# A change to a kernel

A Trainium2 kernel in raw Bass. Each change is traced through the code before it is run; then its result is given, and at the end why.

## The inputs

From the reference program:

~~~python
kernel_name = 'mk_adaln_d2_jaxref_r8_a43de1'
~~~

The reference program's inputs, by name, type and shape:

~~~text
L0_attn_x: float32 [8, 256, 256]
L0_attn_w_qkv: float32 [256, 6144]
L0_attn_w_out: float32 [2048, 256]
L0_ffn_lut: float32 [16]
L0_ffn_gate_idx: int32 [688, 256]
L0_ffn_up_idx: int32 [688, 256]
L0_ffn_down_idx: int32 [256, 688]
L0_c: float32 [8, 256]
L0_wmod: float32 [256, 1536]
L1_attn_Wqkv: float32 [256, 768]
L1_attn_Wproj: float32 [256, 256]
L1_attn_lambda_q1: float32 [8]
L1_attn_lambda_k1: float32 [8]
L1_attn_lambda_q2: float32 [8]
L1_attn_lambda_k2: float32 [8]
L1_ffn_gate_w: float32 [8, 256]
L1_ffn_w1: float32 [8, 352, 256]
L1_ffn_w2: float32 [8, 256, 176]
L1_c: float32 [8, 256]
L1_wmod: float32 [256, 1536]
~~~

## The kernel

This version passes the check below. Parts that the changes do not touch are left out, as marked.

~~~python
from contextlib import ExitStack
import concourse.bass as bass
from concourse import mybir
F32 = mybir.dt.float32
F32R = mybir.dt.float32r
I32 = mybir.dt.int32
ALU = mybir.AluOpType
ACT = mybir.ActivationFunctionType
AX = mybir.AxisListType.X
P = 128
B, T, C = 8, 256, 256
CC = C // P
TT = T // P
H0, D0 = 16, 128
SCALE0 = D0 ** -0.5
LUT, INTER = 16, 688
FK = -(-INTER // P)
FP = FK * P
H1, D1 = 16, 8
SCALE1 = D1 ** -0.5
# ... lines 21 to 23 left out
EI = E1 * I1
EK = EI // P
NARROW_AT = {0: (1, 0), 2: (1, 1), 4: (2, 0), 6: (2, 1), 8: (3, 0), 10: (3, 1)}
DIFF_AT = 7
PREP_AT = 10
STEPS = 4 * B
OFF = 8
PIECE = 1024
RING = 3
NEG = -(2.0 ** 100)
FLAT_B = 2 * CC * FP + FK * C
PART = -(-FLAT_B // (B - 1) // 4) * 4
NB = -(-FLAT_B // PIECE)
NGU = -(-2 * CC * EI // PIECE)
def repeat(ap, axis, n):
    ap = ap.unsqueeze(axis)
    shape = list(ap.shape)
    shape[axis] = n
    return ap.broadcast_to(shape)
def last_user(k, slots, chunks):
    return k - slots if k >= slots else max(j for j in range(chunks) if j % slots == k % slots) - chunks
def program(nc, x_in, c_t0, c_t1, wmod0, wmod1, wqkv0, wout0, lut_b, ffn_idx, w_c, w_vp, lam_v, gatew, w_gu, w_d, out,
            phases=4):
    ctx = ExitStack()
    with ctx:
# ... lines 49 to 51 left out
        def sem(name, events=1, head=0):
            made = ctx.enter_context(nc.semaphore(name))
            per[name], ahead[name] = events, head
            names[id(made)] = name
            return made
        def at(s, step, n=0):
            name = names[id(s)]
            return step * per[name] + (n + 1 + ahead[name])
        names = {}
        bank = [ctx.enter_context(nc.psum_tensor(f"bank{i}", [P, 512], F32)) for i in range(8)]
        tr_ps, y_ps = bank[6], bank[7]
# ... lines 63 to 66 left out
        raw = sb("raw", [P, RING, PIECE])
# ... lines 68 to 83 left out
        work = sb("work", [P, 2048])
# ... lines 85 to 108 left out
        euler = sb("euler", [P, TT, E1])
        r_l = sb("r_l", [P, TT, E1])
        r_e = sb("r_e", [P, TT, E1])
# ... lines 112 to 114 left out
        W = sb("W", [P, 32768], F32R)
# ... lines 116 to 118 left out
        pt = sb("pt", [P, 2, 2, TT, T], F32R)
# ... lines 120 to 127 left out
        WB = W[:, 0:2 * FLAT_B].rearrange("p (l n) -> p l n", l=2)
# ... lines 129 to 132 left out
        WC = W[:, C0:C0 + 8192].rearrange("p (l m c n) -> p l m c n", l=2, m=4, c=CC)
        WVP = W[:, C0 + 8192:C0 + 10240].rearrange("p (l n) -> p l n", l=2)
# ... lines 135 to 137 left out
        WGU = W[:, G0:G0 + 4 * CC * EI].rearrange("p (l n) -> p l n", l=2)
        WG1 = WGU[:, :, 0:CC * EI].rearrange("p l (c n) -> p l c n", c=CC)
        WU1 = WGU[:, :, CC * EI:2 * CC * EI].rearrange("p l (c n) -> p l c n", c=CC)
        WDD = W[:, 0:2 * EK * C].rearrange("p (l n) -> p l n", l=2)
        WD1 = WDD.rearrange("p l (k n) -> p l k n", k=EK)
        sel = W[0:E1, G0 + 4 * CC * EI:G0 + 4 * CC * EI + EI]
        gur = pt
        def gu_slot(k, part):
            return pt[:, k % 2, part, k // 2 % 2, :]
        sg = work[:, 0:512].rearrange("p (s n) -> p s n", s=2)
        guf = work[:, 512:1024].rearrange("p (s n) -> p s n", s=2)
        def gated(k):
            return work[:, (512, 768, 1536, 1792)[k % 4]:][:, 0:T]
        pc = work[:, 0:1536].rearrange("p (s m n) -> p s m n", s=2, m=2)
        v1 = work[:, 1536:2048].rearrange("p (t n) -> p t n", t=TT)
        ptf = raw[:, 2, 0:768].rearrange("p (s n) -> p s n", s=2)
# ... lines 154 to 160 stand in the diff
        comb_r = qk[0:E1, 0, :, 0, :]
        s_const = sem("s_const")
        s_pool = sem("s_pool")
        raw_in = [sem(f"raw_in{i}") for i in range(RING)]
# ... lines 165 to 196 left out
        def piece(kind, g):
# ... lines 198 to 201 left out
            return cols(wqkv0, "qkv".index(kind) * H0 * D0 + 512 * g, 512)
# ... lines 203 to 209 left out
        def slot(n):
            return raw[:, n % RING, :].rearrange("p (c n) -> p c n", c=4 if pieces[n][0] == "o" else CC)
        flat = raw[:, :, :].rearrange("p s n -> p (s n)")
        idx = flat[:, 0:PART].bitcast(I32)
# ... lines 214 to 219 stand in the diff
                return WO[:, part, 4 * g:4 * (g + 1), :]
            if kind == "v":
                return WV[:, part, :, 512 * g:512 * (g + 1)]
            return WQK[:, part, :, "qk".index(kind), 512 * g:512 * (g + 1)]
        qk_full, qk_hi, qk_lo = sem("qk_full", H0), sem("qk_hi", H0), sem("qk_lo", H0, OFF)
        s_full, s_max, s_exp = sem("s_full", H0), sem("s_max", H0), sem("s_exp", H0, OFF)
        s_rden, s_norm = sem("s_rden", H0), sem("s_norm", H0)
        pt_full, pt_hi, pt_lo = sem("pt_full", H0), sem("pt_hi", H0), sem("pt_lo", H0, OFF)
        o_full, o_hi, o_lo = sem("o_full", H0), sem("o_hi", H0), sem("o_lo", H0, OFF)
# ... lines 229 to 235 stand in the diff
        entry = sem("entry", LUT, OFF)
        pchain = sem("pchain", LUT - 1, OFF)
        pchain2 = sem("pchain2")
        dec_out_1 = sem("dec_out_1")
        bc_hi = sem("bc_hi")
        wc_ok, wd_ok, lam_ok, lam_exp, lane_ok = (sem(n) for n in ("wc_ok", "wd_ok", "lam_ok", "lam_exp", "lane_ok"))
        gu_full, gu_silu, gu_mul = sem("gu_full", FK), sem("gu_silu", FK), sem("gu_mul", FK, OFF)
        gu_hi, gu_lo, down_done = sem("gu_hi", FK), sem("gu_lo", FK, OFF), sem("down_done", FK, OFF)
        eg_full, eg_silu, eg_up, eg_mul = (
            sem("eg_full", EK), sem("eg_silu", EK), sem("eg_up", EK, OFF), sem("eg_mul", EK, OFF))
        eg_hi, eg_lo, edown = sem("eg_hi", EK), sem("eg_lo", EK, OFF), sem("edown", EK, OFF)
        bc_full = sem("bc_full", EK, OFF)
        lg_full, lg_max, lg_sub, lg_exp, cb_ok, cbt_full, cb_hi, cb_lo = (
            sem("lg_full"), sem("lg_max"), sem("lg_sub"), sem("lg_exp"), sem("cb_ok"), sem("cbt_full"), sem("cb_hi"), sem("cb_lo", 1, OFF))
        dr_chain, r_rec = sem("dr_chain", 6), sem("r_rec")
        v1_full, v1_ok = sem("v1_full"), sem("v1_ok", 1, OFF)
        c_full, c_hi, c_ok = sem("c_full", 8), sem("c_hi", 8), sem("c_ok", 8, OFF)
        e_full, e_max, e_exp, e_diff = sem("e_full", H1), sem("e_max", H1), sem("e_exp", H1, OFF), sem("e_diff", H1)
        e_rec, e_rat = sem("e_rec", H1), sem("e_rat", H1)
        t_full, t_ok, av_done = sem("t_full", H1), sem("t_ok", H1, OFF), sem("av_done", H1, OFF)
# ... lines 256 to 258 left out
        def narrow_ps(g, m):
            return tr_ps if (g, m) == (0, 1) else bank[0]
        @block.sync
        def _(sp):
            sp.sem_inc(x_store, 16)
            sp.sem_inc(x_load, 16)
            x9 = x_in.rearrange("(s t p) c -> s p t c", t=TT, p=P)
            sp.dma_start(x_cur[:, :, :], x9[0]).then_inc(x_first, 16)
            for n, (kind, g) in enumerate(pieces):
# ... lines 268 to 273 left out
                sp.dma_start(slot(n), piece(kind, g)).then_inc(raw_in[n % RING], 16)
# ... lines 275 to 277 left out
            for first, last in ((0, min(3, phases) * B), (3 * B, phases * B)):
# ... lines 279 to 281 left out
                with sp.Fori(first, last) as s:
                    sp.wait_ge(x_moved, at(x_moved, s))
                    sp.sem_inc(sp_carrier, 1)
                    dst = x_steps[s + B] if first == 0 else out_steps[s - 3 * B]
                    sp.dma_start(dst, x_out[:, :, :]).then_inc(x_store, 16)
                    sp.dma_start(x_next[:, :, :], x_steps[s + 2]).then_inc(x_load, 16)
                    sp.wait_ge(x_store, at(x_store, s, 15))
                    sp.sem_inc(sp_carrier, 1)
            if phases < 4:
                sp.dma_start(out, x_dram[8 * phases * T:8 * (phases + 1) * T, :]).then_inc(x_first, 16)
                sp.wait_ge(x_first, 48)
            sp.wait_ge(x_load, 16 * 8 * phases + 16)
        @block.gpsimd
        def _(pool):
# ... lines 296 to 303 left out
            pool.sem_inc(pchain, OFF)
            def rstd_stage(s):
                pool.wait_ge(var_ok, at(var_ok, s))
                nc.gpsimd.tensor_tensor(rstd[:, :], ve[:, :], mhalf[:, 0:TT], ALU.pow).then_inc(rstd_ok, 1)
# ... lines 308 to 323 left out
            pool.sem_inc(dec_out_1, 1)
            ffn_parts = ffn_idx.rearrange("p (b n) -> b p n", b=B)
            pool.dma_start(idx, ffn_parts[0]).then_inc(idx_in, 16)
            with pool.Fori(1, B) as b:
                for j in range(1, LUT):
                    pool.wait_ge(entry, at(entry, b - 1, j))
                    if j > 1:
                        pool.sem_inc(p_carrier, 1)
# ... lines 332 to 334 left out
                pool.sem_inc(p_carrier, 1)
                pool.dma_start(ffn_w.rearrange("p (b n) -> b p n", b=B - 1)[b - 1], decoded).then_inc(dec_out, 16)
                pool.dma_start(idx, ffn_parts[b]).then_inc(idx_in, 16)
                pool.wait_ge(dec_out, b * 16)
# ... lines 339 to 402 stand in the diff
                        pool.dma_start(x_early, x_steps[2 * B + b + 1]).then_inc(early_in, 16)
                    if b:
                        pool.wait_ge(d_read, at(d_read, b - 1))
                        nc.gpsimd.tensor_tensor(square[:, :, :], y_t[:, :, :], y_t[:, :, :], ALU.mult
                                                ).then_inc(d_square, 1)
                        pool.wait_ge(rms_in, at(rms_in, b - 1))
                        nc.gpsimd.tensor_tensor(ssum[:, :], ssum[:, :], mhalf[:, :], ALU.pow).then_inc(rms_ok, 1)
                        pool.wait_ge(rms_ok, at(rms_ok, b - 1))
# ... lines 411 to 439 stand in the diff
                    pool.sem_inc(p_carrier, 1)
                    pool.wait_ge(x_store, at(x_store, 2 * B + b + 1, 15))
                    pool.sem_inc(p_carrier, 1)
                    pool.dma_start(x_early, x_steps[3 * B + b + 1]).then_inc(early_in, 16)
                    rstd_stage(b + 3 * B + 1)
                    router(b + 1)
        @block.scalar
        def _(act):
            act.sem_inc(s_exp, OFF)
            act.sem_inc(e_exp, OFF)
            act.sem_inc(t_ok, OFF)
            act.sem_inc(v1_ok, OFF)
            act.sem_inc(y_ev, OFF)
# ... lines 453 to 456 left out
            def split(x):
                n = pieces.index(x)
                act.wait_ge(raw_in[n % RING], 16 * (n // RING + 1))
                act.activation(wa(x, 0), slot(n), ACT.Copy, scale=SCALE0 if x[0] == "q" else 1.0).then_inc(raw_hi, 1)
# ... lines 461 to 467 left out
            def finish(s, y_ps=y_ps, ready=None):
                if ready:
                    done, batch, last_one = ready
                    act.wait_ge(done, at(done, batch, last_one))
# ... lines 472 to 484 left out
            def head_step(b, i, cur=True, prev=True):
                if cur:
                    act.wait_ge(qk_full, at(qk_full, b, i))
                    nc.scalar.activation(qk[:, i % 2, 0].rearrange("p m n -> p (m n)"), bank[i % 2][:, :], ACT.Copy
                                         ).then_inc(qk_hi, 1)
                if cur and i == H0 - 1:
                    prep(b + 1)
                n = i - 3
                if n >= 0 and cur or n < 0 and prev:
                    act.wait_ge(o_full, at(o_full, b, n))
                    act.wait_ge(proj_done, at(proj_done, b, n - 4))
                    nc.scalar.activation(ot[:, n % 4, 0, :], bank[4][:, 0:T], ACT.Copy).then_inc(o_hi, 1)
                n = i - 1
                if n >= 0 and cur or n < 0 and prev:
                    act.wait_ge(s_max, at(s_max, b, n))
                    for t in range(TT):
                        last = nc.scalar.activation(probs[:, n % 2, t, :], bank[2][:, t * T:(t + 1) * T], ACT.Exp,
                                                    bias=nmax[:, n % 2, t:t + 1], accum_out=den[:, n % 2, t:t + 1])
                    last.then_inc(s_exp, 1)
                if cur and i % 2 == 0:
                    act.wait_ge(v_full, at(v_full, b, i // 2))
                    nc.scalar.activation(v[:, i // 4 % 2, 0, i // 2 % 2, :], bank[5][:, :], ACT.Copy).then_inc(v_hi, 1)
                n = i - 2
                if n >= 0 and cur or n < 0 and prev:
                    act.wait_ge(pt_full, at(pt_full, b, n))
                    nc.scalar.activation(pt[:, n % 2, 0].rearrange("p t n -> p (t n)"), bank[3][:, :], ACT.Copy
                                         ).then_inc(pt_hi, 1)
                if i == 3 and prev:
                    finish(b - 1, ready=(proj_done, b - 1, H0 - 1))
            nc.scalar.activation(warm[:, :], mhalf[:, 0:1], ACT.Exp)
            for i in range(H0):
                head_step(0, i, prev=False)
                for x in late_pieces.get(i, []):
                    if x not in mods:
                        split(x)
# ... lines 520 to 532 stand in the diff
                    if k == 4 and cur:
                        prep(b + B + 1, bank[4])
                    if cur:
# ... lines 536 to 539 left out
                    if n >= 0 and cur or n < 0 and prev:
                        act.wait_ge(gu_mul, at(gu_mul, b, n))
                        act.wait_ge(down_done, at(down_done, b, last_user(n % FK, 4, FK) - (n < 0) * FK))
                        nc.scalar.activation(gu_slot(n % FK, 0), guf[:, n % 2, :], ACT.Copy).then_inc(gu_hi, 1)
# ... lines 544 to 550 left out
            if phases > 2:
# ... lines 552 to 556 left out
                def head_step(b, i, cur=True, prev=True, following=True):
                    n = i - 2
                    if n >= 0 and cur or n < 0 and prev:
                        act.wait_ge(t_full, at(t_full, b, n))
                        act.wait_ge(av_done, at(av_done, b, n - 2))
                        nc.scalar.activation(ptf[:, n % 2, :], bank[4][:, 0:384], ACT.Copy).then_inc(t_ok, 1)
                    if i == 2 and cur:
                        act.wait_ge(v1_full, at(v1_full, b))
                        act.wait_ge(av_done, at(av_done, b - 1, H1 - 1))
                        nc.scalar.activation(v1[:, :, :].rearrange("p t n -> p (t n)"), tr_ps[:, :], ACT.Copy
                                             ).then_inc(v1_ok, 1)
                    if cur and i in NARROW_AT:
                        narrow(b, *NARROW_AT[i])
                    if i == 15 and following:
                        narrow(b + 1, 0, 1)
                    if i == PREP_AT + 2 and cur:
                        prep(b + 2 * B + 1)
                    if cur:
                        act.wait_ge(e_max, at(e_max, b, i))
                        for t in range(TT):
                            keys = (t + 1) * P
                            ps = bank[(1, 3)[i % 2] if t else (2, 5)[i % 2]]
                            for m in range(2):
                                last = nc.scalar.activation(pc[:, i % 2, m, t * P:t * P + keys],
                                                            ps[:, m * keys:(m + 1) * keys], ACT.Exp,
                                                            bias=nmax1[:, i % 2, t, m:m + 1],
                                                            accum_out=den1[:, i % 2, t, m:m + 1])
                        last.then_inc(e_exp, 1)
                    if i == DIFF_AT + 2 and prev:
                        finish(b + 2 * B - 1, tr_ps)
                    if i == 13 and following:
# ... lines 588 to 594 stand in the diff
                for i in range(H1):
                    head_step(0, i, prev=False)
                with act.Fori(1, B - 1) as b:
                    for i in range(H1):
                        head_step(b, i)
                for i in range(H1):
                    head_step(B - 1, i, following=False)
                for i in range(DIFF_AT + 4):
                    head_step(B, i, cur=False, following=False)
            if phases > 3:
                def chunk(b, k, cur=True, prev=True):
                    if k == 1 and cur:
                        act.wait_ge(cbt_full, at(cbt_full, b))
                        act.wait_ge(bc_full, at(bc_full, b - 1, EK - 1))
                        nc.scalar.activation(comb_r[:, 0], bank[3][0:E1, 0:T], ACT.Copy).then_inc(cb_hi, 1)
                    if k == 3 and prev:
                        finish(b + 3 * B - 1, ready=(edown, b - 1, EK - 1))
# ... lines 612 to 616 left out
                        nc.scalar.activation(sg[:, k % 2, :], bank[k % 3][:, 0:T], ACT.Silu).then_inc(eg_silu, 1)
                    n = k - 2
                    if n >= 0 and cur or n < 0 and prev:
                        act.wait_ge(eg_mul, at(eg_mul, b, n))
                        act.wait_ge(edown, at(edown, b, last_user(n % EK, 4, EK) - (n < 0) * EK))
                        nc.scalar.activation(gu_slot(n % EK, 0), gated(n % EK), ACT.Copy).then_inc(eg_hi, 1)
                for k in range(EK):
                    chunk(0, k, prev=False)
                with act.Fori(1, B) as b:
                    for k in range(EK):
                        chunk(b, k)
                for k in range(4):
                    chunk(B, k, cur=False)
        @block.vector
        def _(dve):
            seq = [0]
            def link(ins):
                seq[0] += 1
                ins.then_inc(dchain, 1)
                dve.wait_ge(dchain, seq[0])
            for s_ in (qk_lo, pt_lo, o_lo, v_lo, x_moved, d_read, entry, gu_lo, eg_lo, gu_mul, eg_mul, eg_up, c_ok, cb_lo):
                dve.sem_inc(s_, OFF)
            link(nc.vector.memset(mod[:, STEPS:, :], 0.0))
            def table(l):
                dve.wait_ge(mod_ps, 3 * (l + 1))
                part = mod[:, 2 * B * l:2 * B * (l + 1), :]
                src = (bank[0], tr_ps)[l][:, 0:96].rearrange("p (u k b) -> p u b k", u=2, k=6)
# ... lines 644 to 655 left out
            def prep_stats(s, x):
# ... lines 657 to 665 left out
                dve.sem_inc(carrier, 1)
# ... lines 667 to 670 left out
            def prep_apply(s, x, xn=xn):
                if xn is x_out:
                    dve.wait_ge(x_store, at(x_store, s - 2, 15))
                    dve.sem_inc(carrier, 1)
# ... lines 675 to 682 left out
            def prep_low(s, free=None):
                dve.wait_ge(h_hi, at(h_hi, s))
                if free:
                    dve.wait_ge(free[0], at(*free))
                    dve.sem_inc(carrier, 1)
                nc.vector.tensor_copy(h[:, 0], h_f[:, :, :]).then_inc(h_high, 1)
                dve.wait_ge(h_high, at(h_high, s))
                nc.vector.tensor_tensor(h[:, 1], h_f[:, :, :], h[:, 0].bitcast(F32), ALU.subtract).then_inc(h_ok, 1)
# ... lines 691 to 693 left out
            def finish(s, late=False):
                dve.wait_ge(yt_full, at(yt_full, s))
                if late:
                    dve.wait_ge(x_load, at(x_load, s - 1, 15))
                    dve.sem_inc(carrier, 1)
                    dve.wait_ge(x_store, at(x_store, s - 1, 15))
                    dve.sem_inc(carrier, 1)
                nc.vector.tensor_tensor(x_out[:, :, :], x_cur[:, :, :],
                                        tr_ps[:, :].rearrange("p (t n) -> p t n", t=TT), ALU.add).then_inc(dcom2, 1)
                dve.wait_ge(dcom2, at(dcom2, s))
                nc.vector.tensor_copy(x_cur[:, :, :], x_next[:, :, :]).then_inc(x_moved, 1)
            def split(x):
                n = splits.index(x)
                dve.wait_ge(raw_hi, n + 1)
                nc.vector.scalar_tensor_tensor(out=wa(x, 1), in0=slot(pieces.index(x)),
                                               scalar=SCALE0 if x[0] == "q" else 1.0, in1=wa(x, 0).bitcast(F32),
                                               op0=ALU.mult, op1=ALU.subtract).then_inc(raw_used, 1)
# ... lines 711 to 731 left out
            def head_step(b, i, cur=True, prev=True):
                if cur:
                    dve.wait_ge(qk_hi, at(qk_hi, b, i))
                    nc.vector.tensor_tensor(qk[:, i % 2, 1].rearrange("p m n -> p (m n)"), bank[i % 2][:, :],
                                            qk[:, i % 2, 0].rearrange("p m n -> p (m n)").bitcast(F32),
                                            ALU.subtract).then_inc(qk_lo, 1)
# ... lines 738 to 745 left out
                if n >= 0 and cur or n < 0 and prev:
                    dve.wait_ge(o_hi, at(o_hi, b, n))
                    nc.vector.tensor_tensor(ot[:, n % 4, 1, :], bank[4][:, 0:T], ot[:, n % 4, 0, :].bitcast(F32),
                                            ALU.subtract).then_inc(o_lo, 1)
                if cur and prev and 2 <= i < 2 + LUT // 2:
                    if i == 2:
                        dve.wait_ge(idx_in, b * 16)
                        dve.sem_inc(carrier, 1)
                    for j in (2 * i - 4, 2 * i - 3):
                        if j == 0:
                            dve.wait_ge(dec_out_1, b)
                            dve.sem_inc(carrier, 1)
                        if j > 2:
                            dve.wait_ge(pchain, at(pchain, b - 1, j - 3))
                            dve.sem_inc(carrier, 1)
# ... lines 761 to 777 left out
                if n >= 0 and cur or n < 0 and prev:
                    dve.wait_ge(pt_hi, at(pt_hi, b, n))
                    nc.vector.tensor_tensor(pt[:, n % 2, 1].rearrange("p t n -> p (t n)"), bank[3][:, :],
                                            pt[:, n % 2, 0].rearrange("p t n -> p (t n)").bitcast(F32),
                                            ALU.subtract).then_inc(pt_lo, 1)
# ... lines 783 to 791 left out
            for i in range(H0):
                head_step(0, i, prev=False)
# ... lines 794 to 798 left out
            with dve.Fori(1, B) as b:
                for i in range(H0):
# ... lines 801 to 812 stand in the diff
                    if cur:
                        dve.wait_ge(gu_lo, at(gu_lo, b, k - 2))
                        dve.wait_ge(gu_silu, at(gu_silu, b, k))
                        nc.vector.tensor_tensor(guf[:, k % 2, :], sg[:, k % 2, :], bank[k % 4][:, T:2 * T], ALU.mult
                                                ).then_inc(gu_mul, 1)
                    n = k - 1
                    if n >= 0 and cur or n < 0 and prev:
                        dve.wait_ge(gu_hi, at(gu_hi, b, n))
                        nc.vector.tensor_tensor(gu_slot(n % FK, 1), guf[:, n % 2, :],
                                                gu_slot(n % FK, 0).bitcast(F32), ALU.subtract).then_inc(gu_lo, 1)
# ... lines 823 to 826 left out
                    if k == 1 and cur:
                        dve.wait_ge(early_in, at(early_in, b, 15))
                        dve.sem_inc(carrier, 1)
# ... lines 830 to 839 left out
            if phases > 2:
# ... lines 841 to 848 left out
                def output(b, stage):
                    if stage == 0:
                        dve.wait_ge(av_done, at(av_done, b, H1 - 1))
                        r1 = repeat(rall_old[:, :, :].rearrange("p h t -> p t h"), 3, 16)
                        nc.vector.tensor_tensor(y_t[:, :, :].rearrange("p t (h d) -> p t h d", h=H1),
                                                y_ps[:, :].rearrange("p (t h d) -> p t h d", t=TT, h=H1),
                                                r1, ALU.mult).then_inc(d_read, 1)
                    else:
# ... lines 857 to 860 left out
                        dve.sem_inc(carrier, 1)
                        cc = (1.0 - LAMBDA_INIT) ** 2
                        nc.vector.tensor_scalar(ssum[:, :], ssum[:, :], 1.0 / (16 * cc), EPS / cc, ALU.mult, ALU.add
                                                ).then_inc(rms_in, 1)
                def head_step(b, i, cur=True, prev=True, following=True):
                    if cur:
# ... lines 867 to 871 left out
                                                           ps[:, 0:2 * keys].rearrange("p (m n) -> p m n", m=2),
                                                           AX, ALU.max, negate=True)
# ... lines 874 to 881 stand in the diff
                    if i == 14 and following:
                        narrow(b + 1, 0, 0)
# ... lines 884 to 887 left out
                    if n >= 0 and cur or n < 0 and prev:
                        dve.wait_ge(e_exp, at(e_exp, b, n))
                        nc.vector.reciprocal(rall[:, n % H1, :, :], den1[:, n % 2, :, :]).then_inc(e_rec, 1)
                        dve.wait_ge(e_rec, at(e_rec, b, n))
                        nc.vector.scalar_tensor_tensor(out=ratio[:, n % 2, :], in0=den1[:, n % 2, :, 0],
                                                       scalar=nlam[:, 0:1], in1=rall[:, n % H1, :, 1], op0=ALU.mult,
                                                       op1=ALU.mult).then_inc(e_rat, 1)
                        dve.wait_ge(e_rat, at(e_rat, b, n))
                        for t in range(TT):
                            lo, hi = t * P, t * P + (t + 1) * P
# ... lines 898 to 908 left out
                    if i == PREP_AT - 1 and cur:
                        dve.wait_ge(early_in, at(early_in, b + B, 15))
                        dve.sem_inc(carrier, 1)
# ... lines 912 to 916 left out
                    if i == 15 and following:
# ... lines 918 to 920 left out
                for i in range(H1):
                    head_step(0, i, prev=False)
                with dve.Fori(1, B - 1) as b:
                    for i in range(H1):
                        head_step(b, i)
                for i in range(H1):
                    head_step(B - 1, i, following=False)
                for i in range(DIFF_AT + 5):
                    head_step(B, i, cur=False, following=False)
            if phases > 3:
                link(nc.vector.memset(comb[:, :, :], 0.0))
                def router_logits(b):
                    dve.wait_ge(lg_full, at(lg_full, b))
                    nc.vector.tensor_reduce(r_max[:, :], bank[3][:, 0:TT * E1].rearrange("p (t e) -> p t e", t=TT), AX,
                                            ALU.max).then_inc(lg_max, 1)
                    dve.wait_ge(lg_max, at(lg_max, b))
                    nc.vector.tensor_tensor(r_l[:, :, :], bank[3][:, 0:TT * E1].rearrange("p (t e) -> p t e", t=TT),
                                            repeat(r_max[:, :], 2, E1), ALU.subtract).then_inc(lg_sub, 1)
                def router_weights(b):
                    dve.wait_ge(lg_exp, at(lg_exp, b))
# ... lines 941 to 945 left out
                    ej = repeat(r_e[:, :, :], 2, E1)
                    ee = repeat(r_e[:, :, :], 3, E1)
                    tr = repeat(tri[:, :, :], 1, TT)
# ... lines 949 to 961 left out
                def chunk(b, k, cur=True, prev=True):
# ... lines 963 to 968 left out
                    if cur:
                        dve.wait_ge(eg_silu, at(eg_silu, b, k))
                        dve.wait_ge(eg_lo, at(eg_lo, b, last_user(k, 4, EK)))
# ... lines 972 to 974 left out
                    if n >= 0 and cur or n < 0 and prev:
                        dve.wait_ge(bc_full, at(bc_full, b, n))
                        dve.sem_inc(carrier, 1)
# ... lines 978 to 981 left out
                    if n >= 0 and cur or n < 0 and prev:
                        dve.wait_ge(eg_hi, at(eg_hi, b, n))
                        nc.vector.tensor_tensor(gu_slot(n % EK, 1), gated(n % EK),
                                                gu_slot(n % EK, 0).bitcast(F32), ALU.subtract).then_inc(eg_lo, 1)
# ... lines 986 to 989 left out
                    if k == 3 and cur:
                        dve.wait_ge(early_in, at(early_in, b + 2 * B, 15))
                        dve.sem_inc(carrier, 1)
                        prep_stats(b + 3 * B + 1, x_early)
                    if k == 4 and cur:
                        prep_apply(b + 3 * B + 1, x_early, xn_early)
                    if k == 7 and cur:
                        router_logits(b + 1)
                    if k == 9 and cur:
                        router_weights(b + 1)
                router_logits(0)
                router_weights(0)
                for k in range(EK):
                    chunk(0, k, prev=False)
                with dve.Fori(1, B) as b:
                    for k in range(EK):
                        chunk(b, k)
                for k in range(5):
                    chunk(B, k, cur=False)
        @block.tensor
        def _(pe):
            for s_ in (proj_done, av_done, down_done, edown, bc_full):
                pe.sem_inc(s_, OFF)
            pe.wait_ge(c_silu, 1)
            def modulation(x):
                n = pieces.index(x)
                l, ps = int(x[0]), (bank[0], tr_ps)[int(x[0])]
                pe.wait_ge(raw_in[n % RING], 16 * (n // RING + 1))
# ... lines 1018 to 1053 left out
            def head_step(b, i, cur=True, prev=True):
                if cur:
# ... lines 1056 to 1064 left out
                    last.then_inc(qk_full, 1)
# ... lines 1066 to 1075 left out
                if n >= 0 and cur or n < 0 and prev:
# ... lines 1077 to 1080 left out
                    three(bank[4][:, 0:T],
                          lambda j, a: v[:, n // 4 % 2, a, j, (n % 4) * P:(n % 4 + 1) * P],
                          lambda j, a: pt[:, n % 2, a, j, :], TT).then_inc(o_full, 1)
# ... lines 1084 to 1098 left out
                if n >= 0 and cur or n < 0 and prev:
# ... lines 1100 to 1109 left out
                    last.then_inc(proj_done, 1)
# ... lines 1111 to 1126 left out
            if phases > 1:
                pe.wait_ge(raw2_used, NB)
# ... lines 1129 to 1158 left out
                with pe.Fori(1, B) as b:
                    for k in range(FK):
                        chunk(b, k)
# ... lines 1162 to 1168 stand in the diff
                    if x == 0:
                        pe.wait_ge(c_ok, at(c_ok, b, 2 * g + m - 1 - ((g, m) in ((0, 1), (1, 0)))))
                    last = three(narrow_ps(g, m)[:, x * T:(x + 1) * T],
                                 lambda j, a: WC[:, a, 2 * m + x, j, g * P:(g + 1) * P],
# ... lines 1173 to 1180 left out
                def head_step(b, i, cur=True, prev=True, following=True):
                    if cur:
                        g, lo = i // 4, 32 * (i % 4)
                        if i % 4 == 0:
                            pe.wait_ge(c_ok, at(c_ok, b, 2 * g + 1))
                        pe.wait_ge(e_exp, at(e_exp, b, i - 2))
# ... lines 1187 to 1249 left out
                    if i == DIFF_AT + 1 and prev:
                        pe.wait_ge(dr_lo, at(dr_lo, b - 1))
                        for c in range(CC):
                            last = three(tr_ps[:, c * T:(c + 1) * T], lambda j, a: WP1[:, a, j, c * P:(c + 1) * P],
                                         lambda j, a: dr[:, a, j, :], CC)
                        last.then_inc(y_full, 1)
                    if i == DIFF_AT + 3 and prev:
# ... lines 1257 to 1259 left out
                for i in range(H1):
                    head_step(0, i, prev=False)
                with pe.Fori(1, B - 1) as b:
                    for i in range(H1):
                        head_step(b, i)
                for i in range(H1):
                    head_step(B - 1, i, following=False)
                for i in range(DIFF_AT + 4):
                    head_step(B, i, cur=False, following=False)
            if phases > 3:
                pe.wait_ge(wd_ok, NGU + 3)
                def router(b):
                    pe.wait_ge(h_hi, at(h_hi, b + 3 * B))
                    pe.wait_ge(cb_lo, at(cb_lo, b - 1))
                    for t in range(TT):
                        for c in range(CC):
                            last = nc.tensor.matmul(bank[3][:, t * E1:(t + 1) * E1], h_f[:, c, t * P:(t + 1) * P],
                                                    gw_sb[:, c, :], start=(c == 0), stop=(c == CC - 1))
                    last.then_inc(lg_full, 1)
                def weights_transposed(b):
                    pe.wait_ge(cb_ok, at(cb_ok, b))
                    for t in range(TT):
                        last = nc.tensor.transpose(bank[3][:, t * P:(t + 1) * P], comb[:, t, :], ident[:, :])
                    last.then_inc(cbt_full, 1)
                def spread(b, k):
                    k %= EK
                    pe.wait_ge(eg_mul, at(eg_mul, b, last_user(k, 2, EK)))
# ... lines 1287 to 1299 left out
                def chunk(b, k, cur=True, prev=True):
                    if cur:
                        if k == 0:
                            pe.wait_ge(h_ok, at(h_ok, b + 3 * B))
                        pe.wait_ge(eg_up, at(eg_up, b, last_user(k, 3, EK)))
# ... lines 1305 to 1308 left out
                    if k == 0 and prev:
                        spread(b - 1, EK - 1)
# ... lines 1311 to 1320 left out
                        prep(b + 3 * B + 1, xn_early)
                    if k == 6 and cur:
                        router(b + 1)
                    if k == EK - 1 and cur:
                        weights_transposed(b + 1)
                router(0)
                weights_transposed(0)
                for k in range(EK):
                    chunk(0, k, prev=False)
                with pe.Fori(1, B) as b:
                    for k in range(EK):
                        chunk(b, k)
                for k in range(5):
                    chunk(B, k, cur=False)
# ... lines 1335 to 1369 left out
~~~

## The check

Each version is built for the chip and then run in the instruction-level simulator with its race detector on. The run must end, and the outputs must be finite and agree with the reference within bounds. A version can fail by a data race, a semaphore race, a deadlock, NaN or inf, wrong values, a read of memory that it has not written, or a refusal by the build. The simulator fills memory that was never written with NaN and refuses most reads of bytes that still belong to an earlier tile.

## Change 1, to the kernel above

~~~diff
--- before.py
+++ after.py
@@ -154,7 +154,7 @@
         x_early = spare[:, 0:512].rearrange("p (t n) -> p t n", t=TT)
         xn_early = spare[:, 512:1024].rearrange("p (t n) -> p t n", t=TT)
         square = spare[:, 1024:1536].rearrange("p (t n) -> p t n", t=TT)
-        dr = pt[:, 0]
+        dr = v[:, 0, :, :, T:2 * T]
         comb = work[:, 1024:1280].rearrange("p (t n) -> p t n", t=TT)
         r_gt = work[:, 1280:1408].rearrange("p (t e j) -> p t e j", t=TT, e=E1)
         r_eq = work[:, 1408:1536].rearrange("p (t e j) -> p t e j", t=TT, e=E1)
@@ -214,6 +214,8 @@
         decoded = flat[:, PART:2 * PART]
         def entries(j):
             return decoded if j == 0 else flat[:, (2 + j % 2) * PART:(3 + j % 2) * PART]
+        def raw_b(n):
+            return work[:, 1024:2048] if n == 3 else raw[:, n % 4, :]
         def wa(x, part):
             kind, g = x
             if kind == "o":
@@ -229,7 +231,7 @@
         v_full, v_hi, v_lo = sem("v_full", 8), sem("v_hi", 8), sem("v_lo", 8, OFF)
         proj_done = sem("proj_done", H0, OFF)
         ffn_w = nc.dram_tensor("ffn_w", (P, (B - 1) * PART), F32).ap()
-        raw2_in = [sem(f"raw2_in{i}") for i in range(RING)]
+        raw2_in = [sem(f"raw2_in{i}") for i in range(NB)]
         raw2_used = sem("raw2_used")
         small_in = sem("small_in")
         idx_in, dec_out = sem("idx_in"), sem("dec_out")
@@ -339,64 +341,62 @@
                 pool.sem_inc(dec_out_1, 1)
                 rstd_stage(b + 1)
             if phases > 1:
-                def load2(n, src, width):
-                    pool.dma_start(raw[:, n % RING, 0:width], src).then_inc(raw2_in[n % RING], 16)
                 pool.wait_ge(idx_in, 16 * B)
                 for n in range(NB):
-                    if n >= RING:
-                        pool.wait_ge(raw2_used, n - RING + 1)
-                    load2(n, ffn_w[:, n * PIECE:min((n + 1) * PIECE, FLAT_B)], min(PIECE, FLAT_B - n * PIECE))
-                chain = [0]
+                    lo, width = n * PIECE, min(PIECE, FLAT_B - n * PIECE)
+                    if n == 4:
+                        pool.wait_ge(raw2_used, 1)
+                    pool.dma_start(raw_b(n)[:, 0:width], ffn_w[:, lo:lo + width]).then_inc(raw2_in[n], 16)
+                count = {"chain": 0, "load": B}
                 def link(ins):
-                    chain[0] += 1
+                    count["chain"] += 1
                     ins.then_inc(pchain2, 1)
-                    pool.wait_ge(pchain2, chain[0])
-                def split_flat(n, dst, lo, width, done):
-                    link(nc.gpsimd.tensor_copy(dst[:, 0, lo:lo + width], raw[:, n % RING, 0:width]))
-                    link(nc.gpsimd.tensor_tensor(dst[:, 1, lo:lo + width], raw[:, n % RING, 0:width],
+                    pool.wait_ge(pchain2, count["chain"])
+                def load(place, src):
+                    pool.dma_start(place, src).then_inc(idx_in, 16)
+                    count["load"] += 1
+                    pool.wait_ge(idx_in, 16 * count["load"])
+                def load_split(place, src, dst, lo, width, done):
+                    place = place[:, 0:width]
+                    load(place, src)
+                    link(nc.gpsimd.tensor_copy(dst[:, 0, lo:lo + width], place))
+                    link(nc.gpsimd.tensor_tensor(dst[:, 1, lo:lo + width], place,
                                                  dst[:, 0, lo:lo + width].bitcast(F32), ALU.subtract))
                     pool.sem_inc(done, 1)
-                pool.wait_ge(raw2_used, NB)
-                pool.wait_ge(proj_done, at(proj_done, B - 1, H0 - 1))
-                load2(NB, w_c, 1024)
-                load2(NB + 1, w_vp, 1024)
-                later = [(w_gu, n * PIECE, min(PIECE, 2 * CC * EI - n * PIECE)) for n in range(NGU)]
+                def split_c(m):
+                    for c in range(CC):
+                        src = repeat(q[:, m, c].rearrange("p (h d) -> p h d", d=D1), 2, 4)
+                        hi = WC[:, 0, m, c].rearrange("p (h r d) -> p h r d", r=4, d=D1)
+                        lo = WC[:, 1, m, c].rearrange("p (h r d) -> p h r d", r=4, d=D1)
+                        link(nc.gpsimd.tensor_copy(hi, src))
+                        link(nc.gpsimd.tensor_tensor(lo, src, hi.bitcast(F32), ALU.subtract))
+                    pool.sem_inc(wc_ok, 1)
+                pool.wait_ge(raw2_used, 3)
+                q = raw[:, 2, :].rearrange("p (m c n) -> p m c n", m=4, c=CC)
+                load(raw[:, 2, :], w_c)
+                pool.wait_ge(qk_full, at(qk_full, B - 1, H0 - 1))
+                for m in (0, 2):
+                    link(nc.gpsimd.tensor_scalar(q[:, m], q[:, m], SCALE1, None, ALU.mult))
+                split_c(0)
                 for b in range(B):
                     pool.wait_ge(xn_ok, at(xn_ok, B + b))
+                    if b == 0:
+                        pool.wait_ge(proj_done, at(proj_done, B - 1, H0 - 1))
                     pool.wait_ge(x_store, at(x_store, b + 1, 15))
                     pool.dma_start(x_early, x_steps[B + b + 1]).then_inc(early_in, 16)
                     rstd_stage(B + b + 1)
-                    if b == 0:
-                        n = NB
-                        pool.wait_ge(raw2_in[n % RING], 16 * (n // RING + 1))
-                        q = raw[:, n % RING, :].rearrange("p (m c n) -> p m c n", m=4, c=CC)
-                        for m in (0, 2):
-                            link(nc.gpsimd.tensor_scalar(q[:, m], q[:, m], SCALE1, None, ALU.mult))
-                    if b in (0, 1):
-                        for m in (2 * b, 2 * b + 1):
-                            for c in range(CC):
-                                src = repeat(q[:, m, c].rearrange("p (h d) -> p h d", d=D1), 2, 4)
-                                hi = WC[:, 0, m, c].rearrange("p (h r d) -> p h r d", r=4, d=D1)
-                                lo = WC[:, 1, m, c].rearrange("p (h r d) -> p h r d", r=4, d=D1)
-                                link(nc.gpsimd.tensor_copy(hi, src))
-                                link(nc.gpsimd.tensor_tensor(lo, src, hi.bitcast(F32), ALU.subtract))
-                        pool.sem_inc(wc_ok, 1)
-                    if b == 2:
-                        n = NB + 1
-                        load2(NB + 2, *[w_gu[:, 0:PIECE], PIECE])
-                        pool.wait_ge(raw2_in[n % RING], 16 * (n // RING + 1))
-                        split_flat(n, WVP, 0, 1024, wc_ok)
-                    if b >= 2:
-                        k = b - 2
-                        n = NB + 2 + k
-                        if k + 1 < NGU:
-                            load2(n + 1, w_gu[:, (k + 1) * PIECE:min((k + 2) * PIECE, 2 * CC * EI)],
-                                  min(PIECE, 2 * CC * EI - (k + 1) * PIECE))
-                        pool.wait_ge(raw2_in[n % RING], 16 * (n // RING + 1))
-                        split_flat(n, WGU, k * PIECE, later[k][2], wd_ok)
+                    if b < 3:
+                        split_c(b + 1)
+                    if b == 3:
+                        load_split(raw[:, 0], w_vp, WVP, 0, PIECE, wc_ok)
             if phases > 2:
                 pool.wait_ge(down_done, at(down_done, B - 1, FK - 1))
+                def router(b):
+                    pool.wait_ge(lg_sub, at(lg_sub, b))
+                    nc.gpsimd.tensor_tensor(r_e[:, :, :], euler[:, :, :], r_l[:, :, :], ALU.pow).then_inc(lg_exp, 1)
                 for b in range(B + 1):
+                    if b == B:
+                        router(0)
                     if b < B:
                         pool.wait_ge(xn_ok, at(xn_ok, 2 * B + b))
                         pool.wait_ge(x_store, at(x_store, B + b + 1, 15))
@@ -411,29 +411,24 @@
                         yv = y_t[:, :, :].rearrange("p t (h d) -> p t h d", h=H1)
                         rr = repeat(ssum[:, :].rearrange("p (t h) -> p t h", t=TT), 3, 16)
                         nc.gpsimd.tensor_tensor(yv, yv, rr, ALU.mult).then_inc(d_ok, 1)
-                    if b == 0:
+                    if b < B:
+                        rstd_stage(2 * B + b + 1)
+                    if b < NGU // 2:
+                        for k in (2 * b, 2 * b + 1):
+                            lo, width = k * PIECE, min(PIECE, 2 * CC * EI - k * PIECE)
+                            load_split(raw[:, k % 2], w_gu[:, lo:lo + width], WGU, lo, width, wd_ok)
+                    if b == NGU // 2:
                         link(nc.gpsimd.memset(flat[0:E1, 0:EI], 1.0))
                         for cmp, base, sign in ((ALU.is_ge, 0, 1), (ALU.is_ge, I1 - 1, -1)):
                             link(nc.gpsimd.affine_select(out=flat[0:E1, 0:EI], in_=flat[0:E1, 0:EI], compare_op=cmp,
                                                          fill=0.0, base=base, pattern=[[sign, EI]],
                                                          channel_multiplier=-sign * I1))
                         link(nc.gpsimd.tensor_copy(sel, flat[0:E1, 0:EI]))
-                    if 1 <= b <= 3:
-                        lo = (b - 1) * PIECE
-                        width = min(PIECE, EK * C - lo)
-                        pool.dma_start(raw[:, b % 2, 0:width], w_d[:, lo:lo + width]).then_inc(idx_in, 16)
-                        pool.wait_ge(idx_in, 16 * (B + b))
-                        link(nc.gpsimd.tensor_copy(WDD[:, 0, lo:lo + width], raw[:, b % 2, 0:width]))
-                        link(nc.gpsimd.tensor_tensor(WDD[:, 1, lo:lo + width], raw[:, b % 2, 0:width],
-                                                     WDD[:, 0, lo:lo + width].bitcast(F32), ALU.subtract))
-                        pool.sem_inc(wd_ok, 1)
-                    if b < B:
-                        rstd_stage(2 * B + b + 1)
+                    if NGU // 2 < b <= NGU // 2 + 3:
+                        k = b - NGU // 2 - 1
+                        lo, width = k * PIECE, min(PIECE, EK * C - k * PIECE)
+                        load_split(raw[:, k % 2], w_d[:, lo:lo + width], WDD, lo, width, wd_ok)
             if phases > 3:
-                def router(b):
-                    pool.wait_ge(lg_sub, at(lg_sub, b))
-                    nc.gpsimd.tensor_tensor(r_e[:, :, :], euler[:, :, :], r_l[:, :, :], ALU.pow).then_inc(lg_exp, 1)
-                router(0)
                 pool.wait_ge(x_copy, 32)
                 with pool.Fori(0, B) as b:
                     pool.wait_ge(xn_ok, at(xn_ok, 3 * B + b))
@@ -520,13 +515,14 @@
             with act.Fori(1, B) as b:
                 for i in range(H0):
                     head_step(b, i)
-            for i in range(4):
-                head_step(B, i, cur=False)
+            for i in range(5):
+                if i < 4:
+                    head_step(B, i, cur=False)
+                if phases > 1:
+                    lo, width = i * PIECE, min(PIECE, FLAT_B - i * PIECE)
+                    act.wait_ge(raw2_in[i], 16)
+                    nc.scalar.activation(WB[:, 0, lo:lo + width], raw_b(i)[:, 0:width], ACT.Copy).then_inc(bc_hi, 1)
             if phases > 1:
-                for n in range(NB):
-                    lo, width = n * PIECE, min(PIECE, FLAT_B - n * PIECE)
-                    act.wait_ge(raw2_in[n % RING], 16 * (n // RING + 1))
-                    nc.scalar.activation(WB[:, 0, lo:lo + width], raw[:, n % RING, 0:width], ACT.Copy).then_inc(bc_hi, 1)
                 def chunk(b, k, cur=True, prev=True):
                     if k == 2 and prev:
                         finish(b + B - 1, ready=(down_done, b - 1, FK - 1))
@@ -588,7 +584,7 @@
                         narrow(b + 1, 0, 0)
                     if i == DIFF_AT and prev:
                         act.wait_ge(dt_full, at(dt_full, b - 1))
-                        nc.scalar.activation(dr[:, 0].rearrange("p c n -> p (c n)"), tr_ps[:, :], ACT.Copy
+                        nc.scalar.activation(dr[:, 0], tr_ps[:, :].rearrange("p (c n) -> p c n", c=CC), ACT.Copy
                                              ).then_inc(dr_hi, 1)
                 narrow(0, 0, 0)
                 narrow(0, 0, 1)
@@ -801,12 +797,12 @@
                     head_step(b, i)
             for i in range(6):
                 head_step(B, i, cur=False)
+                if phases > 1 and i < NB:
+                    lo, width = i * PIECE, min(PIECE, FLAT_B - i * PIECE)
+                    dve.wait_ge(bc_hi, i + 1)
+                    nc.vector.tensor_tensor(WB[:, 1, lo:lo + width], raw_b(i)[:, 0:width],
+                                            WB[:, 0, lo:lo + width].bitcast(F32), ALU.subtract).then_inc(raw2_used, 1)
             if phases > 1:
-                for n in range(NB):
-                    lo, width = n * PIECE, min(PIECE, FLAT_B - n * PIECE)
-                    dve.wait_ge(bc_hi, n + 1)
-                    nc.vector.tensor_tensor(WB[:, 1, lo:lo + width], raw[:, n % RING, 0:width],
-                                            WB[:, 0, lo:lo + width].bitcast(F32), ALU.subtract).then_inc(raw2_used, 1)
                 def chunk(b, k, cur=True, prev=True):
                     if k == FK - 1 and cur:
                         prep_low(b + B + 1, free=(gu_full, b, FK - 1))
@@ -874,8 +870,8 @@
                         last.then_inc(e_max, 1)
                     if i == DIFF_AT + 1 and prev:
                         dve.wait_ge(dr_hi, at(dr_hi, b - 1))
-                        nc.vector.tensor_tensor(dr[:, 1].rearrange("p c n -> p (c n)"), tr_ps[:, :],
-                                                dr[:, 0].rearrange("p c n -> p (c n)").bitcast(F32), ALU.subtract
+                        nc.vector.tensor_tensor(dr[:, 1], tr_ps[:, :].rearrange("p (c n) -> p c n", c=CC),
+                                                dr[:, 0].bitcast(F32), ALU.subtract
                                                 ).then_inc(dr_lo, 1)
                     if i == DIFF_AT + 4 and prev:
                         finish(b + 2 * B - 1, late=True)
@@ -1162,7 +1158,7 @@
                 for k in range(4):
                     chunk(B, k, cur=False)
             if phases > 2:
-                pe.wait_ge(wc_ok, 3)
+                pe.wait_ge(wc_ok, 5)
                 def narrow(b, g, m, x):
                     if g == 0:
                         pe.wait_ge(h_ok, at(h_ok, b + 2 * B))
~~~

### Trace

1. Hunks in order.
- `dr` moves from `pt[:, 0]` to `v[:, 0, :, :, T:2 * T]`.
- New `raw_b(n)`: `work[:, 1024:2048]` for n=3, else `raw[:, n % 4, :]`.
- `raw2_in` grows from RING to NB semaphores.
- Pool, phase 1: new FFN load loop, `load`, `load_split`, `split_c`. `w_c` is loaded early into `raw[:, 2]`, and `w_vp` goes to `raw[:, 0]` at b=3. `w_gu` leaves this phase.
- Pool, phase 2: `router` is defined here and `router(0)` is called at the top of trip b == B. `w_gu`, `sel` and `w_d` are loaded on trips 0 to 6. `rstd_stage` moves ahead of them.
- Pool, phase 3: the definition and call of `router(0)` leave.
- ACT and DVE: the WB split is interleaved with the phase 0 tail; the `dr` operands become three-dimensional.
- PE: `wc_ok` goes from 3 to 5.

2. Sizes. FK=6, FP=768, FLAT_B = 4·768 + 6·256 = 4608, NB=5, last piece 512 wide. The old loop ran k=b-2 for b=2..7 with one `wd_ok` each, so NGU is taken as 6; NGU//2 = 3. The `raw_b` slots are raw 0, 1, 2, work, raw 0. With RING=3 nothing is out of bounds.

3. Does load n=4 overwrite raw 0 while it is read? `if n == 4: pool.wait_ge(raw2_used, 1)`. DVE raises `raw2_used` on its read of piece 0, after `dve.wait_ge(bc_hi, i + 1)`, which covers ACT's read. Each piece has its own `raw2_in[n]`, raised 16 once and waited at 16, so no two DMAs share a count. Closed.

4. Could the interleaved tails lock? ACT runs step i, then waits `raw2_in[i]`; DVE runs step i, then waits `bc_hi` i+1. The `raw2_in` waits of ACT's copies of pieces 0 to 3 depend on Pool only; those loads need no tail work. Piece 4 needs `raw2_used` 1, which is DVE after step 0, which needs ACT's copy 0. ACT's copy 4 comes after that. A cycle would require ACT step i to wait for DVE step i+1 or later. The printed parts (o at i-3, pt at i-2) use the same lags on both engines. The DVE steps for `s_max` are partly left out. No cycle shows.

5. May WB be written before the last projection? ACT's copy 0 now precedes `finish`. WB covers W columns 0 to 9216. ACT has already waited `qk_full(7, 15)`, so query and key weights are dead. The layout lines for WQK, WV and WO are left out. Pool's own gate on WC, `qk_full` for m=0 and `proj_done` for the rest, agrees with WQK lying first; this cannot be settled from print. Likewise, phase 0 users of `work[:, 1024:2048]` are left out.

6. `w_c` into raw 2: `pool.wait_ge(raw2_used, 3)` covers piece 2's readers. `idx_in` stands at 16·8=128; `load` waits 144, then 160, one DMA in flight at a time. `split_c` runs for m=0, then 1, 2, 3 on trips 0, 1, 2: four increments, and WVP on trip 3 makes five, which meets `pe.wait_ge(wc_ok, 5)`. Is raw 0 free at trip 3? `xn_ok(11)` comes from phase 1 prep on batch 2, after PE's `raw2_used` NB gate and the chunks that follow it. Closed. ACT's `ptf` in raw 2 comes after PE's gate on 5.

7. `dr` shape: `v` is indexed `v[:, slot, part, j, 512]`, so `dr` is [P, 2, 2, 256]. `dr[:, 0]` is [P, 2, 256] and matches `tr_ps` split by c. PE reads `dr[:, a, j, :]`. ACT writes half 0, DVE writes half 1, and `dr_lo` gates PE. Partition is dim 0 and later steps stay inside the row, as the Trainium skill's SBUF page requires. Other phase 2 aliases of `v` are left out.

8. Phase 2 loads: trips 0, 1, 2 take k = 0..5; trip 3 builds `sel`; trips 4, 5, 6 take `w_d`. `wd_ok` totals 6+3 = 9 = `NGU + 3`. Every raw reuse but that of k = 1 on trip 0 follows a linked read on Pool; that one is covered by the wait for `raw2_used` 3. Counts close.

9. `router(0)` at b == 8: who raises `lg_sub(0)`, and can that engine get there? The line is `pool.wait_ge(lg_sub, at(lg_sub, b))`, with value 1. The only printed increment is in DVE's `router_logits`. DVE first calls `router_logits(0)` in its `phases > 3` block, after the whole phase 2 tail `for i in range(DIFF_AT + 5): head_step(B, i, cur=False, following=False)`.

10. What does that tail need from Pool? On the same trip b=8, below `router(0)`, Pool still has the work of batch 7: wait `d_read(7)`, write `square` and raise `d_square`, wait `rms_in(7)`, raise `rms_ok`, then scale `y_t` and raise `d_ok`. Trip 7 did only batch 6, because these lines use b - 1.

11. DVE's tail at i=8 waits `dr_hi(7)`. ACT raises that after `dt_full(7)`, a PE result. The PE lines that raise `dt_full` are left out, but the `dr` chain carries the normalised `y_t` into the projection, and `d_ok` is the only signal that Pool's in-place scale has been done. DVE's RMS sum likewise consumes `square`. So batch 7's `dt_full` needs Pool to pass `router(0)`.

12. Could `lg_sub` come by another path? `router_logits(0)` waits `lg_full(0)`, raised by PE's `router(0)`, which itself stands after PE's tail `head_step(B, i)`. That tail contains `pe.wait_ge(dr_lo, at(dr_lo, b - 1))` for batch 7. So PE is blocked behind the same chain. No hunk moves the DVE or PE router calls. In the old order `router(0)` followed the loop, after `d_ok(7)`.

13. The cycle: Pool waits for `lg_sub(0)` from DVE; DVE waits for `dr_hi(7)` from ACT; ACT waits for `dt_full(7)` from PE; PE waits for `d_ok(7)` from Pool, queued behind Pool's wait. Queues are in order, so no schedule avoids it.

14. Weighing: the new copies, counts and shapes close as far as they are printed; the W layout, the use of `work` in phase 0 and the aliases of `v` stay open and could give an earlier race. The wait in `router(0)` at b == B is a certain stall at the end of phase 2. The forecast is a deadlock.

Verdict before the run: it deadlocks (chance of passing: 4 in 100).

### Result

The version deadlocked.

~~~text
DeadlockException: Deadlock detected!
simulate(): machine quiescent with 43 timeline(s) still parked — deadlock:
  core 0 I-106: parked on SemWait { wait: SyncWait { sync_type: semaphore, id: 127, ant_name: Some("x_moved"), wait_mode: sem_ge_reg, wait_value: None, wait_reg: Some("SP_tmp_103") }, receive_overhead_ns: 0 }
  core 0 I-1824: parked on SemWait { wait: SyncWait { sync_type: semaphore, id: 212, ant_name: Some("dt_full"), wait_mode: sem_ge_imm, wait_value: Some(8), wait_reg: None }, receive_overhead_ns: 8 }
  core 0 I-3822: parked on SemWait { wait: SyncWait { sync_type: semaphore, id: 217, ant_name: Some("d_square"), wait_mode: sem_ge_imm, wait_value: Some(8), wait_reg: None }, receive_overhead_ns: 7 }
  core 0 I-600: parked on SemWait { wait: SyncWait { sync_type: semaphore, id: 187, ant_name: Some("lg_sub"), wait_mode: sem_ge_imm, wait_value: Some(1), wait_reg: None }, receive_overhead_ns: 35 }
  core 0 I-7537: parked on SemWait { wait: SyncWait { sync_type: semaphore, id: 211, ant_name: Some("d_ok"), wait_mode: sem_ge_imm, wait_value: Some(8), wait_reg: None }, receive_overhead_ns: 29 }
[cut]
~~~

## Trying a fix

Steps 9 to 13 found it: Pool's `lg_sub` wait for 1 stands before batch 7's `square` and `d_ok`, so the waits for `d_square`, `dt_full` and `d_ok` at 8 park. The cut message agrees. `router(0)` can follow the loop, under `phases > 3` like its producer.

~~~diff
--- before.py
+++ after.py
@@ -396,6 +396,4 @@
                     nc.gpsimd.tensor_tensor(r_e[:, :, :], euler[:, :, :], r_l[:, :, :], ALU.pow).then_inc(lg_exp, 1)
                 for b in range(B + 1):
-                    if b == B:
-                        router(0)
                     if b < B:
                         pool.wait_ge(xn_ok, at(xn_ok, 2 * B + b))
@@ -430,4 +428,5 @@
                         load_split(raw[:, k % 2], w_d[:, lo:lo + width], WDD, lo, width, wd_ok)
             if phases > 3:
+                router(0)
                 pool.wait_ge(x_copy, 32)
                 with pool.Fori(0, B) as b:
~~~

Pool now issues batch 7's square, power and scale before it waits for `lg_sub`, so the other engines can finish their phase 2 tails and reach the router. No count changes, and the loads keep their new trips. The run had reached batch 7 without a reported race, which speaks for the new aliases so far. A fault in phase 3, such as in the moved `sel` and `w_d` loads, could still have been hidden, but their counts close. Chance of passing: 88 in 100.

The patched version passed the check.

The pass confirms that `router(0)` after the loop lets batch 7's Pool work finish, and that no second fault was hidden in the simulated run; the patched version was not run on a chip. It cures the fault. Given up is only the early place of the call; the `w_gu`, `sel` and `w_d` trips stay, and no hunk was tested alone. With all four phases run, the end of trip `b == B`, after `d_ok`, would give the same order. The try places the `sel` and `w_d` loads in phase 3, but they stand in the `phases > 2` loop on trips 3 to 6 and had been issued before the stall.

## Why change 1 failed

The deciding rule is in the code: an engine's queue is in order, so a wait placed ahead of an increment holds that increment back, and here the wait's own producer needs it first. Before the change `router(0)` stood after the loop, so Pool had already issued batch 7's increments. The Trainium skill's debugging page names unsatisfiable waits as a cause of hangs, so a chip would hang too (not run).

The trace in hindsight. Steps 9 to 12 decided it; the stalled wait and its cause are the ones named, but the cycle of step 13 is likely longer than the real one.

Step 13, "DVE waits for `dr_hi(7)`": the message shows a wait for `d_square` ≥ 8, which is likely DVE's, so Pool and DVE alone close the cycle. That wait is in left-out lines; step 11 said only that the sum consumes `square`.

Step 4 counts the lags of both engines as printed, but DVE's assignments of `n` for `o` and `pt` stand in left-out lines.

Step 11's `dt_full` needing `d_ok` rested on left-out lines; the parked waits I-1824 and I-7537 support it.

The doubts of steps 5 and 7 (W layout, `work`, aliases of `v`) lie in lines that the patch does not touch, and the patched version passed: the simulator finds no fault there.

To carry over. When a call holding a wait is moved earlier on one engine's queue, list the increments still below it there, and check whether the engine that must meet the wait needs any of them first, itself or through another engine.
